# A change to a kernel

A Trainium2 kernel in raw Bass. Each change is traced through the code before it is run; then its result is given, and at the end why.

## The inputs

The reference program's inputs, by name, type and shape:

~~~text
L0_attn_hidden_states: float32 [8, 512, 128]
L0_attn_Wq: float32 [128, 256]
L0_attn_Wk: float32 [128, 256]
L0_attn_Wv: float32 [128, 128]
L0_attn_Wo: float32 [128, 128]
L0_ffn_Wg: float32 [128, 512]
L0_ffn_bg: float32 [512]
L0_ffn_Wu: float32 [128, 512]
L0_ffn_bu: float32 [512]
L0_ffn_Wd: float32 [512, 128]
L0_ffn_bd: float32 [128]
L0_ffn_Wq: float32 [128, 512]
L0_ffn_keys: float32 [4, 64, 2, 64]
L0_ffn_down_embed: float32 [512, 128]
L0_ffn_up_embed: float32 [512, 128]
L1_attn_norm1_w: float32 [128]
L1_attn_norm2_w: float32 [128]
L1_attn_in_proj_w: float32 [128, 512]
L1_attn_in_proj_b: float32 [512]
L1_attn_conv_w: float32 [256, 1, 3]
L1_attn_conv_b: float32 [256]
L1_attn_dt_w: float32 [256, 64]
L1_attn_dt_b: float32 [64]
L1_attn_bp_w: float32 [256, 64]
L1_attn_bp_b: float32 [64]
L1_attn_cp_w: float32 [256, 64]
L1_attn_cp_b: float32 [64]
L1_attn_s2i_w: float32 [64, 256]
L1_attn_s2i_b: float32 [256]
L1_attn_D_param: float32 [256]
L1_attn_out_w: float32 [256, 128]
L1_attn_out_b: float32 [128]
L1_attn_gate_w: float32 [128, 4]
L1_attn_gate_b: float32 [4]
L1_attn_e_w1: float32 [4, 128, 512]
L1_attn_e_b1: float32 [4, 512]
L1_attn_e_w2: float32 [4, 512, 128]
L1_attn_e_b2: float32 [4, 128]
L1_ffn_Wqkv: float32 [6, 128, 3072]
L1_ffn_q_scale: float32 [6, 64]
L1_ffn_k_scale: float32 [6, 64]
L1_ffn_Wo: float32 [6, 1024, 128]
L1_ffn_ln_g: float32 [6, 128]
L1_ffn_ln_b: float32 [6, 128]
L1_ffn_W1: float32 [6, 128, 682]
L1_ffn_b1: float32 [6, 682]
L1_ffn_W2: float32 [6, 341, 128]
L1_ffn_b2: float32 [6, 128]
~~~

## The kernel

This version passes the check below. Parts that the changes do not touch are left out, as marked.

~~~python
from contextlib import ExitStack
import numpy as np
import concourse.bass as bass
from concourse import mybir
from concourse.alu_op_type import AluOpType as ALU
ACT = mybir.ActivationFunctionType
F32 = mybir.dt.float32
F32R = mybir.dt.float32r
BF16 = mybir.dt.bfloat16
AX = mybir.AxisListType
P = 128
SEQS, SEQ = 8, 512
# ... lines 13 to 15 left out
HEADS, DH = 16, 64
HALF = DH // 2
# ... lines 18 to 29 left out
JOBS = 2 * GROUPS
H_V = 0
H_QK = H_V + HEADS * DH
H_P = H_QK + JOBS * 2 * P
# ... lines 34 to 58 left out
    def nth(self, n, turn=0):
        if isinstance(turn, Turn):
            value = turn.value(self.per, n + self.primed)
        else:
            value = turn * self.per + (n + self.primed) if self.per else n
        assert not isinstance(value, int) or value > 0
        return self.sem, value
    def last(self, turn=0):
# ... lines 67 to 69 left out
def network(nc, xf, wh_dram, wt_dram, tab_dram, const, depth, seqs):
    with ExitStack() as ctx:
# ... lines 72 to 105 left out
        S = ctx.enter_context(nc.psum_tensor("c_S", [P, 4, 512], F32))
        PO = ctx.enter_context(nc.psum_tensor("c_PO", [P, 512], F32))
        PA = ctx.enter_context(nc.psum_tensor("c_PA", [P, 512], F32))
# ... lines 109 to 123 left out
        projected = sig("projected", 2 * JOBS)
        squared = sig("squared", 2 * JOBS)
        prods = sig("prods", 2 * JOBS)
# ... lines 127 to 162 left out
        def v_ready(half, w, turn):
            signals, n = V_READY[half][w]
            return signals[half].nth(n, turn)
# ... lines 166 to 195 left out
        with nc.Block() as block:
            @block.sync
            def _(sp):
                def permute(j, turn):
                    kind, g = j % 2, j // 2
                    sp.wait_ge(*finished.nth(j + 1, turn))
                    for c in range(2):
                        for r in range(2):
                            for half in range(2):
                                i, to = HALF * (2 * c + r), 64 * r + HALF * half
                                sp.dma_start(QK[to:to + HALF, g % 2, kind, c, :], F[i:i + HALF, j % 2, half, :]).then_inc(perm[j].sem, 16)
                def load_piece(k, layer):
                    w = wh_dram[bass.ds(layer, 1)].rearrange("a p c -> (a p) c") if not isinstance(layer, int) else wh_dram[layer]
                    if k >= 3:
                        sp.wait_ge(*split.nth(2 * (k - 3) + 2, Turn(layer, 0, 1)))
                    sp.dma_start(stage[:, k % 3, :], w[:, PIECES[k]:PIECES[k] + 512]).then_inc(wh_in[k % 3].sem, 16)
                def load_scales(layer):
                    w = wh_dram[bass.ds(layer, 1)].rearrange("a p c -> (a p) c") if not isinstance(layer, int) else wh_dram[layer]
                    sp.dma_start(WP[:, :], w[:, H_P:]).then_inc(wp_in.sem, 16)
                def load_tail(layer, lo, hi, done, *free):
                    w = wt_dram[bass.ds(layer, 1)].rearrange("a p c -> (a p) c") if not isinstance(layer, int) else wt_dram[layer]
                    for f in free:
                        sp.wait_ge(*f)
                    sp.dma_start(WT[:, lo:hi], w[:, lo:hi]).then_inc(done.sem, 16)
                def step(n, now, nxt, prev, new, fresh):
                    g, t = divmod(n, TIMES)
                    jk, tk = job_k(g, now, nxt)
                    if t == 1 and tk:
                        permute(jk - 1, tk)
                    if t == 3 and tk:
                        permute(jk, tk)
                    if new is not None:
                        if n == 0:
                            load_scales(new)
                            for k in range(3):
                                load_piece(k, new)
                        for at, k in ((4, 3), (8, 4), (10, 5)):
                            if n == at:
                                load_piece(k, new)
                    if fresh:
                        if n == 4:
                            load_tail(now.layer, T_O, T_1, wo_in, wo_done.nth(PAIRS, prev))
                        if n == 18:
                            load_tail(now.layer, T_1, T_END, wf_in, layer_done.nth(2, prev))
                for k in range(3):
                    load_piece(k, 0)
                load_scales(0)
                sp.dma_start(base[:, :, :], tab_dram).then_inc(base_in.sem, 16)
                load_tail(0, T_O, T_1, wo_in)
                load_tail(0, T_1, T_END, wf_in)
                for k in range(3, 6):
                    load_piece(k, 0)
                turns(sp, step)
            @block.gpsimd
            def _(pool):
                nc.gpsimd.memset(x1s[:, 0:1], 0.0).then_inc(*zeroed.up())
                def normalise(n, turn):
                    pool.wait_ge(*rs_ready.nth(n + 1, turn))
                    m = query(n % TIMES)[1]
                    p = Pb[0:m, n % 3]
                    r = rs[0:m, n % 2, :].unsqueeze(2).broadcast_to([m, 4, SPAN_K])
                    nc.gpsimd.tensor_tensor(p, p, r, ALU.mult).then_inc(*p_ready.up())
                def add_squares(j, turn):
                    pool.wait_ge(*squared.nth(2 * j + 2, turn))
                    if j or not turn.first:
                        pool.wait_ge(*summed.nth(j, turn))
                    nc.gpsimd.tensor_tensor(sqs[:, :], sq[:, 0], sq[:, 1], ALU.add).then_inc(*added.up())
                def rotate(j, turn):
                    pool.wait_ge(*prods.nth(2 * j + 2, turn))
                    if j or not turn.first:
                        pool.wait_ge(*finished.nth(j, turn))
                    nc.gpsimd.tensor_tensor(rot[:, :, :], tAB[:, 0], tAB[:, 1], ALU.add).then_inc(*rotated.up())
                def step(n, now, nxt, prev, new, fresh):
                    g, t = divmod(n, TIMES)
                    jk, tk = job_k(g, now, nxt)
                    jq, tq = job_q(g, now, nxt)
                    m, tm = back(n, 1, now, prev)
                    if t == 1 and tk:
                        add_squares(jk, tk)
                    if tm:
                        normalise(m, tm)
                    if t == 1 and tk:
                        rotate(jk, tk)
                    if t == 3 and tq:
                        add_squares(jq, tq)
                    if t == 4 and tq:
                        rotate(jq, tq)
# ... lines 283 to 292 stand in the diff
                def inverse_norm(j, turn):
                    bank = A_BANK[j % 2]
                    act.wait_ge(*summed.nth(j + 1, turn))
                    nc.scalar.activation(lnr[:, :], bank[:, :], ACT.Ln, bias=col["tiny"], scale=float(2 ** LN_SHIFT)).then_inc(*logs.up())
                    act.wait_ge(*logs.nth(j + 1, turn))
                    nc.scalar.activation(bank[:, :], lnr[:, :], ACT.Exp, bias=col["shift"], scale=-0.5).then_inc(*rinvs.up())
                def v_copy(half, w, bank, turn):
                    act.wait_ge(*v_done[half].nth(w + 1, turn))
                    nc.scalar.activation(V[:, w, 512 * half:512 * half + 512], bank[:, :], ACT.Copy).then_inc(*v_act[half].up())
                def exp(n, turn):
                    m = query(n % TIMES)[1]
                    act.wait_ge(*maxed.nth(n + 1, turn))
                    if n >= 3 or not turn.first:
                        act.wait_ge(*pt_done.nth(n - 2, turn))
                    if n >= 2 or not turn.first:
                        act.wait_ge(*rs_ready.nth(n - 1, turn))
                    for i in range(4):
                        r, c = i // 2, i % 2
                        e = nc.scalar.activation(Pb[0:m, n % 3, i, :], S[0:m, 2 * (n % 2) + r, c * SPAN_K:(c + 1) * SPAN_K], ACT.Exp,
                                                 bias=nb[0:m, n % 2, i:i + 1], scale=1.0, accum_out=sums[0:m, n % 2, i:i + 1])
                    e.then_inc(*exps.up())
                def out_copy(n, turn):
                    g, t = divmod(n, TIMES)
                    q0, m = query(t)
                    act.wait_ge(*pv_done.nth(n + 1, turn))
                    if t == 0 and not turn.first:
                        act.wait_ge(*wo_done.nth(2 * g + 2 - PAIRS, turn))
                    nc.scalar.activation(OT[:, 2 * g:2 * g + 2, q0:q0 + m], PO[:, 0:256].rearrange("p (c q) -> p c q", c=2)[:, :, 0:m], ACT.Copy)\
                        .then_inc(*po_copied.up())
                def norm_squares(turn):
                    act.wait_ge(*cen_done.nth(1, turn))
                    nc.scalar.activation(csq[:, :], PC[:, :], ACT.Square).then_inc(*csq_ready.up())
                def norm_root(turn):
                    act.wait_ge(*var_done.nth(1, turn))
                    nc.scalar.activation(csq[:, :], PA[:, :], ACT.Ln, bias=col["eps5"]).then_inc(*lnv.up())
                    act.wait_ge(*lnv.nth(1, turn))
                    nc.scalar.activation(rstd[:, :], csq[:, :], ACT.Exp, scale=-0.5).then_inc(*rstd_ready.up())
                def gate_copy(c, turn):
                    m = FCH[c][1]
                    act.wait_ge(*g_done.nth(c + 1, turn))
                    nc.scalar.activation(hh[0:m, c], PC[0:m, :], ACT.Copy).then_inc(*g_copied.up())
                def gates(turn):
                    act.wait_ge(*g_copied.nth(3, turn))
                    for c, (_, m) in enumerate(FCH):
                        nc.scalar.activation(hh[0:m, c], hh[0:m, c], ACT.Gelu, bias=par("b1", 3 + c)[0:m, :]).then_inc(*gelus.up())
                    nc.scalar.preload_act_table_set("natural_log_exp_and_others")
                def step(n, now, nxt, prev, new, fresh):
                    g, t = divmod(n, TIMES)
                    jk, tk = job_k(g, now, nxt)
                    jq, tq = job_q(g, now, nxt)
                    m, tm = back(n, 2, now, prev)
                    if prev and n == 6:
                        norm_squares(prev)
                    if prev and n == 7:
                        norm_root(prev)
                    if prev and n in (9, 10, 11):
                        gate_copy(n - 9, prev)
                    if t == 0 and tk:
                        square(jk, 0, tk)
                    if t == 3 and tq:
                        square(jq, 1, tq)
                    if t == 4 and tq:
                        inverse_norm(jq, tq)
                    if tm:
                        out_copy(m, tm)
                    if now:
                        exp(n, now)
                    if t == 0 and tk:
                        square(jk, 1, tk)
# ... lines 362 to 368 stand in the diff
                        v_copy(0, 0, PA, nxt)
                    if n == 18 and nxt:
                        v_copy(0, 3, PA, nxt)
                    if prev and n == 11:
                        gates(prev)
                nc.scalar.preload_act_table_set("natural_log_exp_and_others")
                act.wait_ge(*zeroed.nth(1))
                turns(act, step)
            @block.tensor
            def _(pe):
                def proj(j, half, turn, bank):
                    c = H_QK + j * 2 * P + half * P
                    w, x = slice(c, c + P), turn.seq % 2
                    nc.tensor.matmul(bank[:, :], WH[:, w], xh[:, x], start=True, stop=False)
                    nc.tensor.matmul(bank[:, :], WL[:, w], xh[:, x], start=False, stop=False)
                    nc.tensor.matmul(bank[:, :], WH[:, w], xl[:, x], start=False, stop=True).then_inc(*projected.up())
                def sumsq(j, turn):
                    pe.wait_ge(*added.nth(j + 1, turn))
                    pe.wait_ge(*prods.nth(2 * j + 1, turn))
                    nc.tensor.matmul(A_BANK[j % 2][:, :], ones_head, sqs[:, :], start=True, stop=True).then_inc(*summed.up())
                def v_proj(half, w, bank, turn):
                    x, k0, c = turn.seq % 2, keys(w), slice(H_V + half * 512, H_V + half * 512 + 512)
                    tok = slice(k0, k0 + SPAN_K)
                    nc.tensor.matmul(bank[:, :], xh[:, x, tok], WH[:, c], start=True, stop=False)
                    nc.tensor.matmul(bank[:, :], xh[:, x, tok], WL[:, c], start=False, stop=False)
                    nc.tensor.matmul(bank[:, :], xl[:, x, tok], WH[:, c], start=False, stop=True).then_inc(*v_done[half].up())
                def scores(n, turn):
                    g, t = divmod(n, TIMES)
                    q0, m = query(t)
                    k0 = keys(t)
                    if n >= 2 or not turn.first:
                        pe.wait_ge(*pt_copied.nth(n - 1, turn))
                    if t == 0:
                        pe.wait_ge(*perm[2 * g].nth(128, turn))
                        pe.wait_ge(*perm[2 * g + 1].nth(128, turn))
                    for r in range(2):
                        nc.tensor.matmul(S[0:m, 2 * (n % 2) + r, 0:2 * SPAN_K], const.identb[:, 0:m], const.mask[t > 0],
                                         start=True, stop=False, skip_group_check=True)
                    for c in range(2):
                        for r in range(2):
                            rows = slice(64 * r, 64 * r + 64)
                            mm = nc.tensor.matmul(S[0:m, 2 * (n % 2) + r, c * SPAN_K:(c + 1) * SPAN_K], QK[rows, g % 2, 0, c, q0:q0 + m],
                                                  QK[rows, g % 2, 1, c, k0:k0 + SPAN_K], start=False, stop=c == 1, skip_group_check=True)
                    mm.then_inc(*s_done.up())
                def turn_probs(n, turn):
                    m = query(n % TIMES)[1]
                    pe.wait_ge(*p_ready.nth(n + 1, turn))
                    for r in range(2):
                        for c in range(2):
                            to = 2 * SPAN_K + c * TILE
                            mm = nc.tensor.transpose(S[:, 2 * (n % 2) + r, to:to + m], Pb[0:m, n % 3, 2 * r + c, :], ident[0:m, 0:m])
                    mm.then_inc(*pt_done.up())
                def values(n, turn):
                    g, t = divmod(n, TIMES)
                    m = query(t)[1]
                    pe.wait_ge(*pt_copied.nth(n + 1, turn))
                    if n or not turn.first:
                        pe.wait_ge(*po_copied.nth(n, turn))
                    if g in (0, 2):
                        pe.wait_ge(*v_ready(g // 2, t, turn))
                    for c in range(2):
                        for r in range(2):
                            h = 4 * g + 2 * c + r
                            mm = nc.tensor.matmul(PO[64 * r:64 * r + 64, c * TILE:c * TILE + m], V[:, t, h * DH:(h + 1) * DH],
                                                  PTs[:, n % 2, 2 * r + c, 0:m], start=True, stop=True)
                    mm.then_inc(*pv_done.up())
                def out_proj(p, turn, before):
                    if p == 0:
                        pe.wait_ge(wo_in.sem, turn.layer * 16 + 16)
                        if before:
                            pe.wait_ge(*layer_done.nth(2, before))
                    pe.wait_ge(*po_copied.nth(TIMES * (p // 2 + 1), turn))
                    nc.tensor.matmul(PC[:, :], WT[:, T_O + p * P:T_O + (p + 1) * P], OT[:, p, :], start=p == 0, stop=p == PAIRS - 1,
                                     skip_group_check=True).then_inc(*wo_done.up())
                def centre(turn):
                    pe.wait_ge(*x1_ready.nth(2, turn))
                    nc.tensor.matmul(PC[:, :], const.cen, x1s[:, 0:SEQ], start=True, stop=True).then_inc(*cen_done.up())
                def variance(turn):
                    pe.wait_ge(*csq_ready.nth(1, turn))
                    nc.tensor.matmul(PA[:, :], ones_mean, csq[:, :], start=True, stop=True).then_inc(*var_done.up())
# ... lines 449 to 471 left out
                def step(n, now, nxt, prev, new, fresh):
                    g, t = divmod(n, TIMES)
                    jk, tk = job_k(g, now, nxt)
                    jq, tq = job_q(g, now, nxt)
# ... lines 476 to 478 left out
                    if t == 0 and tk:
                        pe.wait_ge(*{0: v_ready(0, 4, tk), 5: v_ready(1, 1, tk), 10: v_ready(1, 3, tk), 15: v_ready(0, 1, tk)}[n])
                        proj(jk, 0, tk, PB)
                    if n == 1 and prev:
                        out_proj(4, prev, None)
                    if n == 6 and prev:
                        centre(prev)
                    if n == 11 and prev:
                        gate(2, prev)
                    if n == 16 and prev:
                        outer(2, prev)
                    if n == 7 and prev:
                        if now:
                            pe.wait_ge(*prods.nth(2 * jk + 2, tk))
                        variance(prev)
                    if n in (2, 12) and now:
                        if fresh and n == 2:
                            pe.wait_ge(*split.nth(2 * SPLIT_V[1] + 2, Turn(now.layer, 0, 1)))
                        pe.wait_ge(*prods.nth(2 * jk + 2, tk))
                        v_proj(1, {2: 0, 12: 4}[n], PA, now)
                    if n == 17 and nxt:
                        pe.wait_ge(*prods.nth(2 * jk + 2, tk))
                        v_proj(0, 2, PA, nxt)
                    if t == 3 and tq:
                        if jq or not tq.first:
                            pe.wait_ge(*finished.nth(jq, tq))
                        proj(jq, 1, tq, PB)
                    if t == 4 and tq:
                        pe.wait_ge(*prods.nth(2 * jq + 2, tq))
                        v_proj(*{4: (1, 1), 9: (1, 3), 14: (0, 1), 19: (0, 4)}[n], PB, tq)
                        if n == 9:
                            pe.wait_ge(*v_ready(1, 2, now))
                        if n == 14:
                            pe.wait_ge(*v_ready(0, 0, nxt))
                        if n == 19:
                            pe.wait_ge(*v_ready(0, 3, nxt))
                        sumsq(jq, tq)
                    if now:
                        scores(n, now)
                    if tm:
                        values(m, tm)
                    if t == 1 and tk:
                        sumsq(jk, tk)
                    if t == 2 and tq:
                        if n == 12:
                            pe.wait_ge(*shifted.nth(2, tq))
                        if new is not None and n in (12, 17):
                            pe.wait_ge(*split.nth(2 * SPLIT_QK[jq // 2] + 2, Turn(new, 0, 1)))
                        if fresh and n == 7:
                            pe.wait_ge(*split.nth(2 * SPLIT_QK[jq // 2] + 2, Turn(now.layer, 0, 1)))
                        if n == 2:
                            pe.wait_ge(*v_ready(1, 0, now))
                        if n == 7 and prev:
                            pe.wait_ge(*lnv.nth(1, prev))
                        if n == 7 and not prev:
                            pe.wait_ge(*prods.nth(2 * jk + 2, tk))
                        if n == 12 and now:
                            pe.wait_ge(*v_ready(1, 4, now))
                        if n == 17:
                            pe.wait_ge(*v_ready(0, 2, nxt))
                        proj(jq, 0, tq, PA)
                    if now and n in (17, 18, 19):
                        out_proj(n - 17, now, prev)
                    if prev:
                        for p in {0: (3,), 2: (5,), 3: (6, 7)}.get(n, ()):
                            out_proj(p, prev, None)
                        if n in (8, 9):
                            gate(n - 8, prev)
                        if n in (12, 13, 14):
                            value(n - 12, prev)
                        if n == 15:
                            outer(0, prev)
                            outer(1, prev)
                    if t == 0 and tk:
                        pe.wait_ge(*finished.nth(jk, tk))
                        proj(jk, 1, tk, PA)
                    if n == 8 and now:
                        pe.wait_ge(*prods.nth(2 * jq + 1, tq))
                        v_proj(1, 2, PA, now)
                    if n in (13, 18) and nxt:
# ... lines 559 to 564 stand in the diff
            @block.vector
            def _(dve):
                def shift(turn, now):
                    if now and not now.first:
                        dve.wait_ge(*layer_done.nth(-2, now))
                    src, x = xf[:, turn.seq * (SEQ + 1):turn.seq * (SEQ + 1) + SEQ], turn.seq % 2
# ... lines 571 to 580 stand in the diff
                def finish(j, turn):
                    bank = A_BANK[j % 2]
                    dve.wait_ge(*rotated.nth(j + 1, turn))
                    dve.wait_ge(*rinvs.nth(j + 1, turn))
                    if j >= 2:
                        dve.wait_ge(*perm[j - 2].nth(128, turn))
                    elif not turn.first:
                        dve.wait_ge(*perm[j - 2 + JOBS].nth(0, turn))
                    nc.vector.scalar_tensor_tensor(out=F[:, j % 2], in0=bank[:, :].unsqueeze(1).broadcast_to([P, 2, SEQ]), scalar=1.0 / NORM_MIN,
                                                   in1=rot[:, :, :], op0=ALU.min, op1=ALU.mult).then_inc(*finished.up())
                def v_copy(half, w, bank, turn):
                    dve.wait_ge(*v_done[half].nth(w + 1, turn))
                    nc.vector.tensor_copy(V[:, w, 512 * half:512 * half + 512], bank[:, :]).then_inc(*v_dve[half].up())
                def row_max(n, turn):
                    m, b = query(n % TIMES)[1], 2 * (n % 2)
                    dve.wait_ge(*s_done.nth(n + 1, turn))
                    nc.vector.tensor_reduce(nb[0:m, n % 2].rearrange("p (b c) -> p b c", b=2),
                                            S[0:m, b:b + 2, 0:2 * SPAN_K].rearrange("p b (c k) -> p b c k", c=2),
                                            AX.X, ALU.max, negate=True).then_inc(*maxed.up())
                def inv_sum(n, turn):
                    m = query(n % TIMES)[1]
                    dve.wait_ge(*exps.nth(n + 1, turn))
                    if n >= 2 or not turn.first:
                        dve.wait_ge(*p_ready.nth(n - 1, turn))
                    nc.vector.reciprocal(rs[0:m, n % 2], sums[0:m, n % 2]).then_inc(*rs_ready.up())
                def pt_copy(n, turn):
                    m, b = query(n % TIMES)[1], 2 * (n % 2)
                    dve.wait_ge(*pt_done.nth(n + 1, turn))
                    if n >= 2 or not turn.first:
                        dve.wait_ge(*pv_done.nth(n - 1, turn))
                    nc.vector.tensor_copy(PTs[:, n % 2].rearrange("p (b c) q -> p b c q", b=2)[:, :, :, 0:m],
                                          S[:, b:b + 2, 2 * SPAN_K:].rearrange("p b (c q) -> p b c q", c=2)[:, :, :, 0:m]).then_inc(*pt_copied.up())
                HALVES = ((slice(0, 64), 0), (slice(64, P), 1))
                def residual(turn):
                    dve.wait_ge(*wo_done.nth(PAIRS, turn))
                    at = turn.seq * (SEQ + 1)
                    for rows, skew in HALVES:
                        nc.vector.tensor_tensor(x1s[rows, skew:skew + SEQ], PC[rows, :], xf[rows, at + skew:at + skew + SEQ], ALU.add)\
                            .then_inc(*x1_ready.up())
                def scale(turn):
                    dve.wait_ge(*rstd_ready.nth(1, turn))
                    nc.vector.scalar_tensor_tensor(out=xn[:, :], in0=PC[:, :], scalar=par("g"), in1=rstd[:, :],
                                                   op0=ALU.mult, op1=ALU.mult).then_inc(*xnorm.up())
                    dve.wait_ge(*xnorm.nth(1, turn))
                    nc.vector.tensor_scalar(xn[:, :], xn[:, :], par("b"), None, ALU.add).then_inc(*xn_ready.up())
                def hidden(c, turn):
                    m = FCH[c][1]
                    dve.wait_ge(*u_done.nth(c + 1, turn))
                    dve.wait_ge(*gelus.nth(c + 1, turn))
                    nc.vector.scalar_tensor_tensor(out=hh[0:m, c], in0=PC[0:m, :], scalar=par("b1", c)[0:m, :],
                                                   in1=hh[0:m, c], op0=ALU.add, op1=ALU.mult).then_inc(*h_ready.up())
                def finish_turn(turn):
                    dve.wait_ge(*w2_done.nth(1, turn))
                    at = turn.seq * (SEQ + 1)
                    for rows, skew in HALVES:
                        nc.vector.scalar_tensor_tensor(out=xf[rows, at + skew:at + skew + SEQ], in0=PC[rows, :], scalar=par("b2")[rows, :],
                                                       in1=x1s[rows, skew:skew + SEQ], op0=ALU.add, op1=ALU.add).then_inc(*layer_done.up())
                def tables_of(kind, layer):
                    dve.wait_ge(wp_in.sem, layer * 16 + 16)
                    c, s = base[:, 2 * kind], base[:, 2 * kind + 1]
                    first, second = (WP[:, 2 * kind + i:2 * kind + i + 1] for i in range(2))
                    nc.vector.tensor_scalar(TA[:, kind, 0], c, first, None, ALU.mult).then_inc(*tables.up())
                    nc.vector.tensor_scalar(TA[:, kind, 1], s, first, None, ALU.mult).then_inc(*tables.up())
                    nc.vector.tensor_scalar(TB[:, kind, 0], s, second, -1.0, ALU.mult, ALU.mult).then_inc(*tables.up())
                    nc.vector.tensor_scalar(TB[:, kind, 1], c, second, None, ALU.mult).then_inc(*tables.up())
                    dve.wait_ge(*tables.nth(4 * kind + 4, Turn(layer, 0, 1)))
                def divide(k, layer):
                    dve.wait_ge(wh_in[k % 3].sem, layer * 32 + 16 * (k // 3 + 1))
                    c, w = PIECES[k], stage[:, k % 3]
                    hi, lo = WH[:, c:c + 512], WL[:, c:c + 512]
                    nc.vector.tensor_copy(hi, w).then_inc(*split.up())
                    dve.wait_ge(*split.nth(2 * k + 1, Turn(layer, 0, 1)))
                    nc.vector.tensor_tensor(lo, w, hi.bitcast(F32), ALU.subtract).then_inc(*split.up())
                def step(n, now, nxt, prev, new, fresh):
                    g, t = divmod(n, TIMES)
                    jk, tk = job_k(g, now, nxt)
                    jq, tq = job_q(g, now, nxt)
                    m2, t2 = back(n, 2, now, prev)
                    m1, t1 = back(n, 1, now, prev)
                    if t2:
                        pt_copy(m2, t2)
# ... lines 662 to 668 stand in the diff
                        if n == 4:
                            residual(prev)
                        if n == 17:
                            finish_turn(prev)
                    if t == 0 and tk:
                        finish(jk - 1, tk)
                    if t == 1 and tk:
                        products(jk, 1, tk)
                    if n == 2 and now:
                        v_copy(1, 0, PA, now)
                    if n == 12 and now:
                        v_copy(1, 4, PA, now)
                    if n == 17 and nxt:
                        v_copy(0, 2, PA, nxt)
                    if t == 3 and tq and n != 13:
                        products(jq, 0, tq)
                    if now:
                        row_max(n, now)
                    if t == 0 and tk:
                        products(jk, 0, tk)
                    if t == 2 and tk:
                        finish(jk, tk)
                    if n == 7 and prev:
                        scale(prev)
                    if t == 3 and tq:
                        products(jq, 1, tq)
                    if t == 4 and tq:
                        v_copy(*{4: (1, 1), 9: (1, 3), 14: (0, 1), 19: (0, 4)}[n], PB, tq)
                    if n == 9 and nxt:
                        shift(nxt, now)
                    if new is not None:
                        for at, k in ((1, 0), (4, 1), (6, 2), (9, 3), (14, 4), (16, 5)):
                            if n == at:
                                divide(k, new)
                        if n == 11:
                            tables_of(0, new)
                        if n == 14:
                            tables_of(1, new)
                for i in range(2):
                    nc.vector.memset(nb[:, i, :], 0.0).then_inc(*layer_done.prime())
                dve.wait_ge(*zeroed.nth(1))
                shift(Turn(0, 0, seqs), None)
                for k in range(6):
                    divide(k, 0)
                dve.wait_ge(base_in.sem, 16)
                for kind in range(2):
                    tables_of(kind, 0)
                turns(dve, step)
A_Q = 0
A_K = A_Q + HEADS * 64
A_V = A_K + HEADS * 64
A_O = A_V + P
A_G = A_O + 4 * P
A_U = A_G + 512
A_D = A_U + 512
A_DOWN = A_D + 512
A_UP = A_DOWN + 512
A_WQT = A_UP + 512
A_KEYS = A_WQT + 512
A_BG = A_KEYS + 256
A_BU = A_BG + 4
A_BD = A_BU + 4
A_SEL = A_BD + 1
A_SPR = A_SEL + P
A_EPS = A_SPR + 4 * P
A_LOWQ = A_EPS + 4
A_LOWK = A_LOWQ + 1
A_END = A_LOWK + 1
BIG = 1e30
TOP = 8
ROUTED = (1, 6, 11)
SPAN = {0: 0, 1: 512, 3: 896, 2: 1024}
SPANS = 1280
def level0(nc, x, w_dram, const, seqs):
    with ExitStack() as ctx:
        def sb(name, shape, dt=F32):
            return ctx.enter_context(nc.sbuf_tensor("a_" + name, shape, dt))
        def sig(name, per=0, primed=0):
            return Signal(ctx.enter_context(nc.semaphore("a_" + name)), per, primed)
        ident, ones_mean, ones_head, col = const.ident, const.mean, const.head, const.col
# ... lines 749 to 795 left out
        squared = sig("squared", 1)
# ... lines 797 to 833 left out
        with nc.Block() as block:
# ... lines 835 to 854 left out
            def _(act):
# ... lines 856 to 867 left out
                def squares(turn):
                    act.wait_ge(*centred.nth(1, turn))
                    nc.scalar.activation(csq[:, :], cen[:, :], ACT.Square).then_inc(*squared.up())
# ... lines 871 to 934 left out
            def _(pe):
# ... lines 936 to 945 left out
                def variance(turn):
                    pe.wait_ge(*squared.nth(1, turn))
# ... lines 948 to 1205 left out
        S = [STATES, SEQ]
# ... lines 1207 to 1621 left out
    before = np.tril(np.ones((EXPERTS, EXPERTS)), -1).reshape(1, -1)
# ... lines 1623 to 1636 left out
def pack_network(d):
    a = {n[7:]: v for n, v in d.items() if n.startswith("L1_ffn_")}
    H = np.zeros((DEPTH, P, H_END), np.float32)
# ... lines 1640 to 1644 left out
    for i, s in enumerate((a["q_scale"], a["k_scale"])):
        for half in range(2):
            H[:, :, H_P + 2 * i + half] = np.tile(s[:, half * HALF:(half + 1) * HALF], (1, 4))
# ... lines 1648 to 1657 left out
def rotary_tables():
    f = np.float32
    half = np.arange(0, DH, 2, dtype=f)
    inv_freq = f(1.0) / f(10000.0) ** (half / f(DH))
    t = np.arange(SEQ, dtype=f)
    angle = t[:, None] * inv_freq[None, :]
    base = (half + f(0.4 * DH)) / f(1.4 * DH)
# ... lines 1665 to 1710 left out
~~~

## The check

Each version is built for the chip and then run in the instruction-level simulator with its race detector on. The run must end, and the outputs must be finite and agree with the reference within bounds. A version can fail by a data race, a semaphore race, a deadlock, NaN or inf, wrong values, a read of memory that it has not written, or a refusal by the build. The simulator fills memory that was never written with NaN and refuses most reads of bytes that still belong to an earlier tile. The race detector takes semaphore waits and drains, with what follows from them, as order. Queue order serves between TensorE's matmuls and transposes, except in the row-tile case below; on another engine it does not order a compute instruction's write after an earlier compute instruction's read, whatever the distance. It also counts as data races, when nothing orders them, two engines on one PSUM bank and 32-partition quadrant, reads included; two matmuls from different row tiles of one tiling mode into one bank and quadrant; and two Pool instructions in which different Q7 cores both read or both write the same 16 partitions, the cores being counted from each operand's start partition. A wait on an engine's compute instruction covers its earlier compute instructions. Most reads of SBUF or PSUM bytes last written under another tensor's name are refused, padding included.

## Change 1, to the kernel above

~~~diff
--- before.py
+++ after.py
@@ -283,10 +283,10 @@
                 turns(pool, step)
             @block.scalar
             def _(act):
-                def square(j, half, turn):
+                def square(j, half, turn, behind=False):
                     kind = j % 2
                     bank = (B_BANK if half else A_BANK)[kind]
-                    act.wait_ge(*projected.nth(2 * j + half + 1, turn))
+                    act.wait_ge(*(prods if behind else projected).nth(2 * j + half + 1, turn))
                     if not half and (j or not turn.first):
                         act.wait_ge(*added.nth(j, turn))
                     nc.scalar.activation(sq[:, half], bank[:, :], ACT.Square).then_inc(*squared.up())
@@ -362,7 +362,7 @@
                     if t == 1 and tk:
                         inverse_norm(jk, tk)
                     if t == 2 and tq:
-                        square(jq, 0, tq)
+                        square(jq, 0, tq, behind=n == 12)
                     if n == 8 and now:
                         v_copy(1, 2, PA, now)
                     if n == 13 and nxt:
@@ -559,6 +559,8 @@
                         if n == 13 and new is not None:
                             pe.wait_ge(*split.nth(2 * SPLIT_V[0] + 2, Turn(new, 0, 1)))
                         pe.wait_ge(*prods.nth(2 * jq + 1, tq))
+                        if n == 13:
+                            pe.wait_ge(*squared.nth(2 * jq + 1, tq))
                         v_proj(0, {13: 0, 18: 3}[n], PA, nxt)
                 pe.wait_ge(*split.nth(12, Turn(0, 0, 1)))
                 turns(pe, step)
@@ -571,10 +573,10 @@
                     nc.vector.tensor_copy(xh[:, x], src).then_inc(*shifted.up())
                     dve.wait_ge(*shifted.nth(1, turn))
                     nc.vector.tensor_tensor(xl[:, x], src, xh[:, x].bitcast(F32), ALU.subtract).then_inc(*shifted.up())
-                def products(j, half, turn):
+                def products(j, half, turn, free=False):
                     kind = j % 2
                     bank, table = (B_BANK[kind], TB[:, kind]) if half else (A_BANK[kind], TA[:, kind])
-                    dve.wait_ge(*squared.nth(2 * j + half + 1, turn))
+                    dve.wait_ge(*(projected if free else squared).nth(2 * j + half + 1, turn))
                     if j or not turn.first:
                         dve.wait_ge(*rotated.nth(j, turn))
                     nc.vector.tensor_tensor(tAB[:, half], bank[:, :].unsqueeze(1).broadcast_to([P, 2, SEQ]), table, ALU.mult).then_inc(*prods.up())
@@ -662,7 +664,7 @@
                     if prev and n in (13, 14, 15):
                         hidden(n - 13, prev)
                     if n == 13 and tq:
-                        products(jq, 0, tq)
+                        products(jq, 0, tq, free=True)
                     if t1:
                         inv_sum(m1, t1)
                     if prev:
~~~

### Trace

1. The hunks in the diff's order.
 - `square` (ACT) gains `behind`. When it is true, the wait goes from `projected.nth(2j+half+1)` to `prods` at the same index. The bank read and the write to `sq[:, half]` stay.
 - The ACT step at `t == 2` passes `behind=n == 12`.
 - In PE step 13, a wait on `squared.nth(2 * jq + 1, tq)` is added before `v_proj(0, 0, PA, nxt)`.
 - `products` (DVE) gains `free`. When it is true, the wait goes from `squared` to `projected` at the same index. The bank, table and `tAB` accesses stay.
 - DVE step 13 passes `free=True`.

2. Job and bank at n = 12 and 13. `job_q` is left out, but its indices can be read from use. At n = 12 PE waits `shifted.nth(2, tq)`, and around it `v_proj(1, 4, PA, now)` and `v_proj(0, 0, PA, nxt)` mark the change of sequence. Both n = 12 and n = 13 have g = 2, so `jq` and `tq` are the same in the two steps. The use is consistent with jq = 0 of the next turn and jk = 7 of this one. For jq, `proj(jq, 0, tq, PA)` and `A_BANK[kind]` in the square and products name PA for kind 0, and half 1 goes to PB. The new waits are therefore for projected 1, prods 1 and squared 1 of turn tq.

3. Are these the right counts? The three signals are declared alike: `sig("projected", 2 * JOBS)`, `sig("squared", 2 * JOBS)` and `sig("prods", 2 * JOBS)`. Each rises once per half, half 0 before half 1 in its engine's program. On DVE, products(0,0) is the call at n = 13 ahead of `products(jq, 1, tq)`, so prods 2jq+1 is exactly that instruction. On ACT, square(0,0) at n = 12 precedes square(0,1) at n = 13. Each signal has one incrementing engine (PE, ACT, DVE), so no other increment can meet the waits. The same `nth` arithmetic serves them with a register turn. The new order forms no ring by itself: proj, products, square, v_proj.

4. Do DVE and ACT meet on PA? Formerly the order was proj, square, products. Now products(0,0) waits projected 1, and square(0,0) waits prods 1, so the ACT read begins after the DVE read has completed. The PSUM page of the Trainium skill makes two engines reading one bank and quadrant a collision, so this order is needed, and `(prods if behind else projected)` supplies it.

5. Can an earlier ACT access of PA still be running when products(0,0) reads, now that DVE no longer waits for squared 1? Going back: square(7,1) read PA at n = 10, and products(7,1) at n = 11 waited its squared count. PE's `v_proj(1, 4, PA)` at n = 12 waited `prods.nth(2 * jk + 2, tk)`, so it follows both. DVE's v_copy(1,4) read it next, and `pe.wait_ge(*v_ready(1, 4, now))` precedes `proj(jq, 0, tq, PA)`. The wait on projected 1 thus stands after all of them. In a step without `now`, that v_proj and v_copy are both absent; lines that set such a step up are left out, but the squared wait removed there concerned only job 0's own square.

6. The next writer of PA. At n = 13 PE waited only for prods 1, which used to imply squared 1 because products followed the square. That implication is gone: prods 1 can be up while ACT still reads PA. Would `v_proj(0, 0, PA, nxt)` overwrite it? The added `pe.wait_ge(*squared.nth(2 * jq + 1, tq))` stands directly before the matmuls, and prods 1 is also waited. Both readers are finished. n = 18 keeps the old order, because `behind` and `free` are false there.
 Then ACT's v_copy(0,0) waits `v_done`, and sumsq(0) at n = 14 waits `v_ready(0, 0, nxt)` and `added`, so later PA traffic is ordered as well.

7. Other buffers.
 - `sq[:, 0]`: square(0,0) still waits `added.nth(0, tq)`, all earlier adds, when the turn is not the first. Pool waits squared 2jq+2 before reading.
 - `tAB[:, 0]`: products(0,0) still waits `rotated.nth(0, tq)`, so Pool has finished reading. Pool's rotate waits prods 2.
 - `TA[:, 0]`: when new, it is written at n = 11 by `tables_of(0, new)`, which ends with a wait on `tables`; the read at 13 follows.

8. Did the dropped squared wait give DVE knowledge that later instructions rest on? Squared 1 had implied exp(12) and everything earlier on ACT. After products(0,0), `inv_sum(12)` waits `exps.nth(13)`, which is exp(12) itself. Row_max(13) rewrites nb slot 1, last read by exp(11), which that wait covers. Then `products(jq, 1, tq)` waits squared 2, which follows squared 1 on ACT. No write falls into the gap: before `inv_sum` only products writes, into `tAB[:, 0]`, covered in step 7.

9. Deadlock question: ACT now stops at the end of step 12 until DVE is in step 13. Does DVE need any later ACT work first?
 - DVE step 12: inv_sum(11) needs exp(11). v_copy(1,4) needs PE. Row_max(12) needs scores(12). finish(7) needs rinvs of job 7, made by ACT at n = 11. All precede the stop.
 - DVE step 13: pt_copy(11) needs turn_probs(11). Its chain is p_ready 12, Pool's normalise(11), rs_ready 12 by inv_sum(11), exps 12. That is before the stop.
 - `hidden(0, prev)` needs `gelus` 1, from gates at ACT n = 11, and u_done 1 from PE's value(0) at n = 12. The body of `value` is left out; the ACT work it could plausibly need, gate_copy, was issued at n = 9 to 11.
 - products(0,0) needs projected 1 from PE step 12, as it did indirectly before, and old rotated counts.
 So DVE reaches products without ACT step 13.

10. PE side: step 13's new wait sits after scores(13) and values(11). Scores(13) needs pt_copied 12, from DVE before products. values(11) needs po_copied 11, from out_copy(10) at ACT step 12, before `exp(12)` and the square. PE then waits squared 1, which needs only prods 1 and old adds. ACT's exp(13) needs row_max(13), which needs scores(13), already issued ahead of the new wait. Pool's normalise(12) needs inv_sum(12), which follows products on DVE and needs exp(12), already done. No cycle closes.

11. First and last trips. `v_proj` at 13 is guarded by `nxt`, square at 12 and products at 13 by `tq`; with jq belonging to the next turn at g = 2 these appear together, so at the end none of them waits alone. On the first turn `j or not turn.first` skips the added and rotated waits; projected 1 still gates the first read of PA. If a clear of the semaphores stands in lines left out, the printed lines show nothing that separates the new waits from the old ones.

12. Weighing. The reversal carries the order on PA across three engines. The riskiest access is the v_proj(0,0) write to PA against ACT's now later read, and the new squared wait at n = 13 closes it. The values are the same, since both readers only read PA. The forecast is a pass, with the remaining risk in the hidden `value` and turn helpers.

Verdict before the run: it passes the check (chance of passing: 91 in 100).

### Result

The version passed the check. It also gave the right result on a Trainium2 chip.

## Why change 1 passed

A near version failed with a data race:

~~~text
PsumBankConflict: PSUM bank conflict (core 0): DVE READ(c_PA) and the earlier Activation READ(c_PA) both use PSUM bank 5, partitions 0-31, and nothing orders them: the earlier instruction is Activation instruction #859 and engine DVE is only synchronized with Activation instructions through #858.
Prior Instruction I-6156 : ACT Activation wait:S[c_projected]>=1 out=[dt.float32@c_sq_set:[[1024, 128], [1, 512]]] in=[dt.float32@c_PA_set:[[512, 128], [1, 512]], 0, 1, 0] func=ActivationFunctionType.Square  update:S[c_squared]++1
[cut]
~~~

From that version to this one:

~~~diff
--- before.py
+++ after.py
@@ -284,8 +284,8 @@
             @block.scalar
             def _(act):
-                def square(j, half, turn):
+                def square(j, half, turn, behind=False):
                     kind = j % 2
                     bank = (B_BANK if half else A_BANK)[kind]
-                    act.wait_ge(*projected.nth(2 * j + half + 1, turn))
+                    act.wait_ge(*(prods if behind else projected).nth(2 * j + half + 1, turn))
                     if not half and (j or not turn.first):
                         act.wait_ge(*added.nth(j, turn))
@@ -363,5 +363,5 @@
                         inverse_norm(jk, tk)
                     if t == 2 and tq:
-                        square(jq, 0, tq)
+                        square(jq, 0, tq, behind=n == 12)
                     if n == 8 and now:
                         v_copy(1, 2, PA, now)
~~~

The version holds because all PA accesses around job 0 stay in one chain: proj, products, square, v_proj. `products(jq, 0, tq, free=True)` now waits on `projected` in place of `squared`, so DVE no longer follows ACT's square. The riskiest place is therefore the two engines' reads of the same bank. The line that orders them is `act.wait_ge(*(prods if behind else projected).nth(2 * j + half + 1, turn))`, with `behind=n == 12`: ACT starts after DVE's read has completed.

The near version lacks those lines. Its ACT Square carries `wait:S[c_projected]>=1`, the very count DVE waits on. The message names the pair: a DVE READ and an Activation READ of c_PA in bank 5, with DVE synchronized only through #858 while the Square is #859.

The rule comes from the message and the PSUM skill page, which agree: two engines on one bank and quadrant collide, reads included. The page measured ScalarE-read against VectorE-read raising the error on 20 of 20 executes. The near version on a chip: not run.

The reversal moves the last PA reader from DVE to ACT, so prods 1 no longer implies that the Square has read. `pe.wait_ge(*squared.nth(2 * jq + 1, tq))` keeps `v_proj(0, 0, PA, nxt)` behind it. A version without that wait: not run.

The trace in hindsight. Step 4 decided it: the two PA readers need an order, and the `prods` wait gives it; the near version's message confirms exactly this pair. Step 6 closed the next writer. Steps 2 and 11 infer `job_q` from its uses; the near message's `c_projected>=1` agrees with jq = 0. Steps 9 and 10 rest partly on left-out lines: the body of `value`, where `turn_probs` is issued, and the PE definition of `tm`. The passing run settles the deadlock doubt of steps 9 and 10 and, for the checked run, step 11's doubt about lines that clear semaphores.

To carry over. When one of two engines reading the same PSUM bank stops waiting for the other, check that a reversed wait still orders the two reads, and that the bank's next writer waits for whichever reader is now last.
